# A change to a kernel

A Trainium2 kernel in raw Bass for eight cores. Each change is traced through the code before it is run; then its result is given, and at the end why.

## The inputs

From the reference program:

~~~python
kernel_name = 'mk_vit_tower_d1_tok_img256_r4_15c676'
~~~

The reference program's inputs, by name, type and shape, before any split over the cores:

~~~text
x: float32 [32, 64, 64, 64]
L0_tok_ln_q_w: float32 [64]
L0_tok_ln_q_b: float32 [64]
L0_tok_Wq: float32 [64, 64]
L0_tok_ln_kv_w: float32 [64]
L0_tok_ln_kv_b: float32 [64]
L0_tok_Wkv: float32 [128, 64]
L0_tok_proj_w: float32 [64, 64]
L0_tok_proj_b: float32 [64]
L0_attn_f_in_proj_w: float32 [256, 64]
L0_attn_f_in_proj_b: float32 [256]
L0_attn_f_x_proj_w: float32 [384, 128]
L0_attn_f_x_proj_b: float32 [384]
L0_attn_f_dt_bias: float32 [128]
L0_attn_f_A_log: float32 [128, 16]
L0_attn_f_D_skip: float32 [128]
L0_attn_f_out_proj_w: float32 [64, 128]
L0_attn_f_out_proj_b: float32 [64]
L0_attn_b_in_proj_w: float32 [256, 64]
L0_attn_b_in_proj_b: float32 [256]
L0_attn_b_x_proj_w: float32 [384, 128]
L0_attn_b_x_proj_b: float32 [384]
L0_attn_b_dt_bias: float32 [128]
L0_attn_b_A_log: float32 [128, 16]
L0_attn_b_D_skip: float32 [128]
L0_attn_b_out_proj_w: float32 [64, 128]
L0_attn_b_out_proj_b: float32 [64]
L0_attn_norm_w: float32 [64]
L0_attn_norm_b: float32 [64]
L0_attn_conv_w: float32 [64, 1, 3]
L0_attn_conv_b: float32 [64]
L0_ffn_gate_w: float32 [64, 16]
L0_ffn_gate_b: float32 [16]
L0_ffn_w1: float32 [16, 64, 128]
L0_ffn_w2: float32 [16, 64, 128]
L0_ffn_w3: float32 [16, 128, 64]
~~~

## The kernel

This version passes the check below. Parts that the changes do not touch are left out, as marked.

~~~python
from contextlib import contextmanager
import concourse.bass as bass
from concourse import mybir
F32 = mybir.dt.float32
F16 = mybir.dt.float16
BF16 = mybir.dt.bfloat16
ALU = mybir.AluOpType
ACT = mybir.ActivationFunctionType
AX = mybir.AxisListType
CORES = 8
BATCH, C, SIDE, STRIDE, HEADS = 32 // CORES, 64, 64, 4, 8
T = (SIDE // STRIDE) ** 2
N = STRIDE * STRIDE
PIX = N * T
HALVES = 2
STEPS = BATCH // HALVES
COLS = STEPS * T
DI, SN = 128, 16
SP = DI // HEADS
EXPERTS, HID = 16, 128
EPS = 1e-5
BANK = 512
CH = 2 * BANK
KCH = PIX // CH
RUNS = [("f", 0), ("f", 1), ("b", 0), ("b", 1)]
WIDE = HALVES * T
LANDINGS, DECAYS, STATES, HIDDENS, ACTS = 8, 8, 16, 4, 4
PAIRS = N // 2
PIECES = [(k, 2) for k in range(0, N - 2, 2)] + [(N - 2, 1), (N - 1, 1)]
PICKS = HALVES * T // 128
PE_AT = [
    {"skip": 0, "xi": 0, "dtp": 1, "b": 2, "c": 2},
    {"skip": 1, "out": 0, "variance": 0, "xi": 1, "dtp": 2, "b": 3, "c": 3},
    {"skip": 1, "out": 0, "variance": 0, "xi": 1, "dtp": 2, "b": 3, "c": 3},
    {"skip": 1, "out": 0, "centre": 1, "variance": 1, "gate": 2, "turn": 4},
]
ACT_AT = [
# ... lines 38 to 62 stand in the diff
         ("lnq_w", 1), ("lnq_b", 1), ("lnkv_w", 1), ("lnkv_b", 1), ("proj_b", 1)]
for _d in "fb":
    PARTS += [(_d + "_win", 512), (_d + "_wx", 384), (_d + "_wo", 128 if _d == "f" else 64), (_d + "_alog", 16), (_d + "_bxi", 1),
              (_d + "_bz", 1), (_d + "_bdt", 1), (_d + "_dtb", 1), (_d + "_bB", 1), (_d + "_bC", 1),
              (_d + "_skip", 128), (_d + "_bo", 1)]
PARTS += [("norm_w", 1), ("norm_b", 1), ("conv_w", 3), ("conv_b", 1), ("gate", 32), ("gate_b", 16), ("rank", 16)]
AT, _n = {}, 0
for _name, _w in PARTS:
    AT[_name] = (_n, _w)
    _n += _w
PACKED = _n
EARLY = AT["f_win"][0]
class Core:
    def __init__(self, nc):
        self.nc = nc
        self.sems = {}
        self.weights_in = nc.alloc_semaphore("weights_in")
        self.out_written = nc.alloc_semaphore("out_written")
        self.pack = nc.alloc_sbuf_tensor("pack", [128, PACKED], F32)
        self.bsel = nc.alloc_sbuf_tensor("bsel", [128, 4 * 128], F16)
        self.rsel = nc.alloc_sbuf_tensor("rsel", [96, 4 * 128], BF16)
        self.psel = nc.alloc_sbuf_tensor("psel", [128, 4 * 128], BF16)
# ... lines 85 to 87 left out
        self.cols = nc.alloc_sbuf_tensor("cols", [128, 16], F32)
        self.neg_a = nc.alloc_sbuf_tensor("neg_a", [128, 2 * SP], F32)
        self.h = nc.alloc_sbuf_tensor("h", [128, COLS], F32)
        self.x = nc.alloc_sbuf_tensor("x_norm", [128, COLS], F32)
        self.wo_centred = nc.alloc_sbuf_tensor("wo_centred", [128, C], F32)
        self.w_raw = nc.alloc_sbuf_tensor("w_raw", [128, 2 * EXPERTS * HID], F32)
        self.ident = nc.alloc_sbuf_tensor("ident", [128, 128], F32)
        self.w3 = nc.alloc_sbuf_tensor("w3", [128, EXPERTS * C], F32)
        self.arena_words = 39200
        self.arena = nc.alloc_sbuf_tensor("arena", [128, self.arena_words], F32)
        self.psum = nc.alloc_psum_tensor("psum", [128, 8 * BANK], F32)
        self.used = 0
    def p(self, name, i=0, w=None):
        at, width = AT[name]
# ... lines 102 to 107 left out
    def stage(self):
        self.used, self.sems = 0, {}
# ... lines 110 to 113 left out
    def take(self, words, dtype=F32):
        at, self.used = self.used, self.used + words
        assert self.used <= self.arena_words, self.used
        view = self.arena[:, at:at + words]
        return view if dtype == F32 else view.bitcast(dtype)
    def bank(self, b, n=1):
        return self.psum[:, b * BANK:(b + n) * BANK]
def attention_and_tower(core, xin, params, bsel, rsel, psel, weights, out):
    nc, p, S = core.nc, core.p, core.sem
    xt = [core.take(PIX) for _ in range(STEPS)]
    scaled = core.take(3 * 128)
    xsq = core.take(PIX)
    kq = core.take(PIX)
    mean_t = core.take(8 * T)
    v = [core.take(PIX) for _ in range(STEPS)]
    rf, rf_sq, q_musq, q_rstd, q, av_sum = (core.take(T) for _ in range(6))
    musq = core.take(CH)
    rstd = [core.take(CH) for _ in range(2)]
    prob = [core.take(CH) for _ in range(STEPS)]
    gain = core.take(CH)
    hi = core.take(CH // 2, F16)
    prob16 = core.take(CH // 2, F16)
    top, den, rden = (core.take(TQ) for _ in range(3))
    slot = [core.bank(0, 2), core.bank(2, 2)]
    rows = core.bank(4, 2)
    small = core.bank(6)
    qb = core.bank(7)
    folds, fold_cols, late_folds = core.bank(4), core.bank(5), qb[:, T:]
    fold_out = small[:, 0:1]
    core.used = 0
    t = Tower(core)
    tower_sem = lambda name: core.sem("tower_" + name)
    q_bias, o_bias = core.cols[:, 0:1], core.cols[:, 2:3]
# ... lines 147 to 158 left out
        at = slot_uses.index((kind, s, c)) - 2
        return None if at < 0 else (S(slot_freed[slot_uses[at][0]]), KCH * slot_uses[at][1] + slot_uses[at][2] + 1)
    def chunk(c):
        return slice(c * CH, (c + 1) * CH)
    with nc.Block() as block:
        @block.sync
        def _(sp):
            def load_pixels(s):
                for c in range(KCH):
                    sp.dma_start(xt[s][:, chunk(c)], xin[s][:, chunk(c)]).then_inc(S(f"x_in{s}_{c}"), 16)
# ... lines 169 to 175 left out
            for kept, source in zip((core.w_raw, core.ident, core.w3), weights):
                sp.dma_start(kept[:, :], source).then_inc(core.weights_in, 16)
            tower_sync(sp, core, t, tower_sem, out)
        @block.gpsimd
        def _(pool):
            def mean(s, par):
                for c in range(KCH):
                    pool.wait_ge(S(f"x_in{s}_{c}"), 16)
                pool.wait_ge(S("rf_sum"), s)
                x = xt[par]
                pool.tensor_tensor(mean_t, x[:, 0:8 * T], x[:, 8 * T:16 * T], ALU.add).then_inc(S("mean_part"), 1)
                for i, n in enumerate((4, 2)):
                    pool.wait_ge(S("mean_part"), 3 * s + i - 2)
                    pool.tensor_tensor(mean_t[:, 0:n * T], mean_t[:, 0:n * T], mean_t[:, n * T:2 * n * T], ALU.add)\
# ... lines 190 to 193 left out
                pool.tensor_tensor(rf, mean_t[:, 0:T], mean_t[:, T:2 * T], ALU.add).then_inc(S("rf_sum"), 1)
            def weigh_prob(s):
                pool.wait_ge(S("s_exp"), s + 1)
                pool.tensor_tensor(gain, prob[s], rstd[s], ALU.mult).then_inc(S("gain"), 1)
                pool.wait_ge(S("gain"), s + 1)
                pool.wait_ge(S("inv_den"), s + 1)
                pool.tensor_tensor(by_n(prob[s]), by_n(gain), bcast_n(rden, N), ALU.mult).then_inc(S("prob"), 1)
            def halve_early(s, c):
                pool.wait_ge(S("av"), KCH * s + c + 1)
                early = by_n(v[s])[:, :, c * TQ:(c + 1) * TQ]
                pool.tensor_tensor(early[:, 0:8], early[:, 0:8], early[:, 8:16], ALU.add).then_inc(S("av_half"), 1)
# ... lines 205 to 210 left out
            pool.memset(by_seq(t.decay)[:, :, 0:1], 0.0).then_inc(tower_sem("starts"), 1)
# ... lines 212 to 215 left out
        def _(act):
            def pre_x(s, c):
                if s > 0 and c == 0:
                    act.wait_ge(S("sum_x2"), s)
                act.wait_ge(S(f"x_in{s}_{c}"), 16)
                act.activation(xsq[:, chunk(c)], xt[s][:, chunk(c)], ACT.Square).then_inc(S("x_sq"), 1)
            def pre_rf(s):
                act.wait_ge(S("rf_sum"), s + 1)
                act.activation(rf_sq, rf, ACT.Square, scale=1.0 / N).then_inc(S("rf_sq"), 1)
# ... lines 225 to 228 left out
            def pre_q_square(s):
                act.wait_ge(S("q_stats"), s + 1)
                act.activation(q_musq, small[:, 0:T], ACT.Square, scale=1.0 / N).then_inc(S("q_musq"), 1)
            def pre_q_rstd(s):
# ... lines 233 to 235 left out
                act.activation(q_rstd, q_rstd, ACT.Exp, scale=-0.5).then_inc(S("q_rstd"), 1)
            def pre_x_square(s):
# ... lines 238 to 240 left out
                act.activation(musq, rows, ACT.Square).then_inc(S("x_musq"), 1)
            def pre_x_rstd(s, par):
# ... lines 243 to 245 left out
                act.activation(rstd[par], rstd[par], ACT.Exp, scale=-0.5).then_inc(S("x_rstd"), 1)
            def v_out(s, c):
                act.wait_ge(S("v_mm"), KCH * s + c + 1)
                act.activation(v[s][:, c * CH:(c + 1) * CH], slot_of("v", s, c), ACT.Copy).then_inc(S("v_out"), 1)
# ... lines 250 to 252 left out
            def prob_high(s):
# ... lines 254 to 256 left out
                act.activation(hi, prob[s], ACT.Copy).then_inc(S("prob_hi"), 1)
# ... lines 258 to 290 left out
            act.activation(core.neg_a[:, SP:2 * SP], p("b_alog"), ACT.Exp).then_inc(S("a_exp"), 1)
# ... lines 292 to 309 left out
        def _(dve):
            def mean_first(c):
# ... lines 312 to 316 left out
                dve.tensor_tensor(mean_t[:, 0:CH], xt[0][:, chunk(0)] if c == 1 else mean_t[:, 0:CH],
                                  xt[0][:, chunk(c)], ALU.add).then_inc(S("mean_first"), 1)
            def mean_last():
# ... lines 320 to 323 left out
                dve.tensor_tensor(rf, mean_t[:, 0:T], mean_t[:, T:2 * T], ALU.add).then_inc(S("rf_sum"), 1)
            def scale_weights():
# ... lines 326 to 328 left out
                dve.tensor_scalar(scaled[:, 256:384], p("wv"), p("lnkv_w"), None, ALU.mult).then_inc(S("fold_scaled"), 1)
            def fold():
# ... lines 331 to 335 left out
                dve.tensor_scalar(core.cols[:, 0:1], fold_cols[:, 0:1], C ** -0.5, None, ALU.mult).then_inc(S("folded"), 1)
            def fold_out_bias():
                dve.wait_ge(S("bias_o_mm"), 1)
                dve.tensor_tensor(core.cols[:, 2:3], fold_out, p("proj_b"), ALU.add).then_inc(S("bias_o"), 1)
            def fold_late():
# ... lines 341 to 350 left out
                dve.tensor_scalar(core.neg_a[:, :], core.neg_a[:, :], -1.0, None, ALU.mult).then_inc(S("folded"), 1)
            def pre_q_var(s):
                dve.wait_ge(S("q_musq"), s + 1)
                dve.tensor_tensor(q_rstd, small[:, T:2 * T], q_musq, ALU.subtract).then_inc(S("q_var"), 1)
            def pre_q(s):
                dve.wait_ge(S("q_rstd"), s + 1)
                dve.wait_ge(S("q_mm"), s + 1)
                dve.tensor_tensor(qb[:, 0:T], qb[:, 0:T], q_rstd, ALU.mult).then_inc(S("q_scaled"), 1)
            def pre_x(s, par):
                dve.wait_ge(S("sum_x2"), s + 1)
                dve.wait_ge(S("x_musq"), s + 1)
                dve.tensor_tensor(rstd[par], rows, musq, ALU.subtract).then_inc(S("x_var"), 1)
# ... lines 363 to 371 left out
            def split_prob(s):
# ... lines 373 to 375 left out
                dve.scalar_tensor_tensor(prob16, hi, p("dup"), prob[s], ALU.mult, ALU.add).then_inc(S("prob16"), 1)
            def weigh_v(s, c):
# ... lines 378 to 381 left out
                dve.tensor_tensor(quarter, by_n(slot_of("p", s, c)), quarter, ALU.mult).then_inc(S("av"), 1)
# ... lines 383 to 389 left out
            def halve_first(s):
                dve.wait_ge(S("av"), KCH * (s + 1))
                late = by_n(v[s])[:, :, EARLY_HALVES[s] * TQ:T]
                dve.tensor_tensor(late[:, 0:8], late[:, 0:8], late[:, 8:16], ALU.add).then_inc(S("av_part"), 1)
                dve.wait_ge(S("av_half"), sum(EARLY_HALVES[0:s + 1]))
            def finish(s):
                dve.wait_ge(S("o_mm"), s + 1)
                dve.wait_ge(S("h_base"), s + 1)
                cols = core.h[:, bass.ds(s * T, T)]
                dve.tensor_tensor(cols, qb[:, T:2 * T], cols, ALU.add).then_inc(S("h_out"), 1)
            def scale_scores(s):
                dve.wait_ge(S("scores"), s + 1)
                dve.wait_ge(S("x_rstd"), s + 1)
                dve.tensor_tensor(prob[s], rows, rstd[s], ALU.mult).then_inc(S("s_scaled"), 1)
# ... lines 404 to 406 left out
            def centre_scores(s):
                dve.wait_ge(S("s_max"), s + 1)
                dve.tensor_tensor(by_n(prob[s]), by_n(prob[s]), bcast_n(top, N), ALU.subtract).then_inc(S("s_centred"), 1)
            def sum_exp(s):
                dve.wait_ge(S("s_exp"), s + 1)
                dve.tensor_reduce(den, prob[s].rearrange("p (n t) -> p t n", n=N), AX.X, ALU.add).then_inc(S("s_den"), 1)
# ... lines 413 to 477 left out
        def _(pe):
            def quarters(weights, source):
                for half in range(2):
                    for g in range(4):
                        view = by_n(source)[:, half * 8:half * 8 + 8, g * TQ:(g + 1) * TQ]
                        mm = pe.matmul(rows[32 * g:32 * g + 32, half * BANK:(half + 1) * BANK], weights, view,
                                       start=True, stop=True)
                return mm
# ... lines 486 to 492 left out
            def fold_out_bias():
                pe.wait_ge(S("q_var"), 1)
                pe.matmul(fold_out, p("proj"), core.cols[:, 1:2], start=True, stop=True).then_inc(S("bias_o_mm"), 1)
            def fold_late():
# ... lines 497 to 500 left out
                for i, at in ((1, 0), (2, 256)):
                    mm = pe.matmul(late_folds[:, C + i:C + i + 1], p("b_win", at, 128), p("norm_b"), start=True, stop=True)
                mm.then_inc(S("late_fold_mm"), 1)
# ... lines 504 to 514 left out
            def pre_sum(s, par):
                pe.wait_ge(S("folded"), 1)
                for c in range(KCH):
                    pe.wait_ge(S(f"x_in{s}_{c}"), 16)
# ... lines 519 to 525 left out
            def project(weights, source, dst):
                for b in range(2):
                    mm = pe.matmul(dst[:, b * BANK:(b + 1) * BANK], weights, source[:, b * BANK:(b + 1) * BANK],
                                   start=True, stop=True)
                return mm
            def project_k(s, c):
                pe.wait_ge(S(f"x_in{s}_{c}"), 16)
                pe.wait_ge(*slot_before("k", s, c))
                project(core.wk[:, :], xt[s][:, chunk(c)], slot_of("k", s, c)).then_inc(S("k_mm"), 1)
            def project_v(s, c):
                if s == 0 and c == 0:
                    pe.wait_ge(S("folded"), 1)
                if s == 0:
                    pe.wait_ge(S(f"x_in{s}_{c}"), 16)
# ... lines 540 to 590 left out
            project_v(1, 3)
            tower_first(3)
            tower_first(4)
            spread_prob(1, 0)
            spread_prob(1, 1)
            tower_first(5)
            spread_prob(1, 2)
            spread_prob(1, 3)
            tower_first(6)
            finish(1)
            tower_rest()
# ... lines 602 to 609 stand in the diff
        self.soft, self.dt, self.dx, self.rest = (take(WIDE) for _ in range(4))
        self.parts = [take(WIDE // 2, BF16) for _ in range(3)]
        self.rows = [take(4 * WIDE // 2, BF16)]
        self.decay = take(DECAYS * WIDE)
        for pair in (self.xi, self.zs, self.bm, self.cm):
            pair.append(take(WIDE))
# ... lines 616 to 624 stand in the diff
        self.turned = [take(T) for _ in range(2)]
        self.act_h = [take(WIDE) for _ in range(ACTS)]
        self.hidden = [take(WIDE) for _ in range(HIDDENS)]
        self.dx_bank = core.bank(0, 4)
        self.dt_rows = [core.nc.dram_tensor(f"dt_rows{r}", (DI, WIDE), F32).ap() for r in range(len(RUNS))]
        self.y_bank = [core.bank(b) for b in (4, 5)]
        self.low_bank = core.bank(6)
        self.high_bank = core.bank(7)
        self.z_bank = [self.y_bank[1]] + [self.high_bank] * 3
        self.b_bank = [self.y_bank[0]] + [self.high_bank] * 3
        self.h1_bank = [core.bank(b) for b in (0, 1)]
        self.h2_bank = [core.bank(b) for b in (2, 3, 6, 7)]
        self.d_rows = [core.nc.dram_tensor(f"d_rows{j}", (EXPERTS, WIDE), F32).ap() for j in range(2)]
    def norm_banks(self, i):
        if i in (0, 1, 5):
            bank = {0: self.y_bank[0], 1: self.high_bank, 5: self.y_bank[1]}[i]
            return bank[:, 0:T], bank[:, T:2 * T]
        return self.low_bank[:, 0:T], self.high_bank[:, 0:T]
    def out_bank(self, r):
        return self.y_bank[1] if r == 3 else self.low_bank
    def route_banks(self, j):
        bank = self.y_bank[j]
        return bank[:, 0:PICKS * EXPERTS], bank[0:HALVES * EXPERTS, T:2 * T]
    def route_tiles(self, j):
        w = PICKS * EXPERTS
        bank = self.y_bank[j]
        score, key, sent = (bank[:, w * i:w * (i + 1)] for i in (1, 2, 3))
        top, weight, ratio = (bank[:, 3 * T // 2 + PICKS * i:3 * T // 2 + PICKS * (i + 1)] for i in range(3))
        return score, key, sent, top, weight, ratio
def half(view, j):
    return view[:, j * T:(j + 1) * T]
def wide(view, n, w):
    at = n * WIDE % view.shape[-1]
    return view[:, at:at + w * WIDE]
def by_seq(view):
    return view.rearrange("p (s t) -> p s t", t=T)
def tower_tensor(pe, core, t, S):
    p, x, h = core.p, core.x[:, :], core.h[:, :]
    def centre(i):
        j = i % 2
        if i < 2:
            pe.wait_ge(core.sem("h_out"), j + 1)
# ... lines 667 to 670 left out
        pe.matmul(t.norm_banks(i)[0], p("center"), half(h, j), start=True, stop=True).then_inc(S("centred"), 1)
    def variance(i):
# ... lines 673 to 675 left out
        pe.matmul(t.norm_banks(i)[1], p("mean"), t.square[i % 2], start=True, stop=True).then_inc(S("variance"), 1)
    def project_in(r, name):
        d, j = RUNS[r]
        pe.wait_ge(S("x_ready"), r + 1)
        if r == 1:
            pe.wait_ge(S("c_out"), 1)
        at, bank = {"xi": (0, t.low_bank), "z": (256, t.z_bank[r])}[name]
        for q in range(HALVES):
            mm = pe.matmul(bank[:, q * T:(q + 1) * T], p(d + "_win", at + 128 * q, 128), half(x, j), start=True, stop=True)
        mm.then_inc(S(f"{name}_mm"), 1)
    def project_xi(r, name):
        d, _ = RUNS[r]
        i, bank, freed = {"dtp": (0, t.low_bank, "xi"), "b": (1, t.b_bank[r], "z" if r else "xi"), "c": (2, t.low_bank, "dt_relu")}[name]
        pe.wait_ge(S(freed), r + 1)
        pe.matmul(bank, p(d + "_wx", 128 * i, 128), t.xi[r % 2], start=True, stop=True).then_inc(S(f"{name}_mm"), 1)
    def spread_dx(r, i):
        for k in (2 * i, 2 * i + 1):
            n = SP * r + k
# ... lines 694 to 697 left out
                pe.wait_ge(core.sem("av"), KCH * STEPS)
            if k == 4:
                pe.wait_ge(S("dx_rows"), 48 * (r + 1))
            if n >= 4:
                pe.wait_ge(S("scan"), n - 3)
            if k < 4:
                for part in range(3):
                    mm = pe.matmul(wide(t.dx_bank, n, 1), core.psel[:, 128 * k:128 * k + 128], t.parts[part],
                                   start=(part == 0), stop=(part == 2))
                mm.then_inc(S("dx_mm"), 1)
                continue
            pe.matmul(wide(t.dx_bank, n, 1), core.rsel[:, 128 * j:128 * j + 128],
                      t.rows[r % 2][0:96, m * WIDE:(m + 1) * WIDE], start=True, stop=True).then_inc(S("dx_mm"), 1)
    def skip(r):
        d, _ = RUNS[r]
# ... lines 713 to 716 left out
        if r >= 2:
            pe.wait_ge(S("gated"), r - 1)
        pe.matmul(t.y_bank[r % 2], p(d + "_skip"), t.xi[r % 2], start=True, stop=False)
    def sum_states(r, j, first=0, last=3):
        quad = 4 * r + j
        pe.wait_ge(S("ch"), SP * r + 4 * j + last + 1)
        for m in range(first, last + 1):
            mm = pe.matmul(t.y_bank[r % 2][32 * m:32 * m + 32, :], p("ysel", 32 * j, 32),
                           wide(t.state, 4 * quad + m, 1), start=False, stop=(j == 3))
        if last == 3:
            mm.then_inc(S("y_mm"), 1)
    def project_out(r):
        d, j = RUNS[r]
        pe.wait_ge(S("gated"), r + 1)
        if r < 3:
            pe.wait_ge(S("c_out"), min(r + 2, 4))
        weights = core.wo_centred[:, :] if d == "f" else p("b_wo")
        for q in range(HALVES):
            mm = pe.matmul(t.out_bank(r)[64 * q:64 * q + 64, 0:T], weights, t.gate[:, q * T:(q + 1) * T],
                           start=True, stop=True)
        mm.then_inc(S("centred" if d == "f" else "o_mm"), 1)
    def gate_logits(j):
        pe.wait_ge(S("x_ready"), 5 + j)
        for i in range(T // 128):
            mm = pe.matmul(t.route_banks(j)[0][:, 32 * i:32 * i + 32], x[:, j * T + 128 * i:j * T + 128 * i + 128],
# ... lines 742 to 747 stand in the diff
        mm.then_inc(S("turned"), 1)
# ... lines 749 to 766 stand in the diff
        if e == 0:
            pe.wait_ge(S("turned_out"), j + 1)
        for q in range(HALVES):
            mm = pe.matmul(t.y_bank[j][64 * q:64 * q + 64, 0:T], core.w3[:, 64 * e:64 * e + 64],
                           t.hidden[n % HIDDENS][:, q * T:(q + 1) * T], start=(e == 0), stop=(e == EXPERTS - 1))
        mm.then_inc(S("expert_mm"), 1)
    def first(k):
        if k == 0:
            centre(0)
        if k == 1:
            variance(0)
        if k == 2:
            project_in(0, "xi")
# ... lines 780 to 788 left out
    def rest():
        project_in(0, "z")
        centre(1)
        variance(1)
        for r in range(4):
# ... lines 794 to 798 left out
            for k in range(PAIRS):
# ... lines 800 to 807 left out
                if k == at.get("out"):
                    project_out(r - 1)
                if k == at.get("centre"):
                    centre(4)
                if k == at.get("variance"):
                    variance(r + 1)
                if k == at.get("gate"):
                    gate_logits(0)
                if k == at.get("turn"):
                    turn_dispatch(0)
                if k == at.get("xi"):
                    project_in(r + 1, "xi")
                    project_in(r + 1, "z")
                for name in ("dtp", "b", "c"):
                    if k == at.get(name):
                        project_xi(r + 1, name)
        for e in range(EXPERTS):
            expert_in(0, e)
            if e == PE_LAST["states"]:
                sum_states(3, 3, 0, 1)
                sum_states(3, 3, 2, 2)
            if e == PE_LAST["states"] + 1:
# ... lines 830 to 832 left out
            if e == PE_LAST["out"]:
                project_out(3)
            if e == PE_LAST["centre"]:
                centre(5)
            if e == PE_LAST["variance"]:
                variance(5)
            if e == PE_LAST["gate"]:
                gate_logits(1)
            if e == PE_LAST["turn"]:
                turn_dispatch(1)
        for e in range(EXPERTS):
            expert_in(1, e)
            expert_out(EXPERTS + e - LAG)
        for n in range(2 * EXPERTS - LAG, 2 * EXPERTS):
            expert_out(n)
    return first, rest
def tower_chain(engine, t, S):
    def add_dt(r):
        engine.wait_ge(S("dt_ln"), r + 1)
        engine.wait_ge(S("dt_relu"), r + 1)
        engine.tensor_tensor(t.dt, t.dt, t.soft, ALU.add).then_inc(S("dt"), 1)
    def times_xi(r):
        engine.wait_ge(S("dt"), r + 1)
        engine.wait_ge(S("xi"), r + 1)
        if r >= 1:
            engine.wait_ge(S("dx_part"), 3 * r)
        engine.tensor_tensor(t.dx, t.dt, t.xi[r % 2], ALU.mult).then_inc(S("dx"), 1)
    def part_rest(r):
        engine.wait_ge(S("dx_part"), 3 * r + 1)
        engine.tensor_tensor(t.rest, t.dx, t.parts[0], ALU.subtract).then_inc(S("dx_rest"), 1)
    def part_low(r):
        engine.wait_ge(S("dx_part"), 3 * r + 2)
        engine.tensor_tensor(t.parts[2], t.rest, t.parts[1], ALU.subtract).then_inc(S("dx_part"), 1)
    return add_dt, times_xi, part_rest, part_low
def tower_scalar(act, core, t, S):
    p, x = core.p, core.x[:, :]
    def square(i):
        act.wait_ge(S("centred"), i + 1)
        if i >= 2:
            act.wait_ge(S("variance"), i - 1)
        bias = core.cols[:, 5:6] if i in (2, 3) else 0.0
        act.activation(t.square[i % 2], t.norm_banks(i)[0], ACT.Square, bias=bias).then_inc(S("squares"), 1)
    def inverse_root(i):
        act.wait_ge(S("variance"), i + 1)
        if i >= 2:
            act.wait_ge(S("x_ready"), i - 1)
        act.activation(t.rstd[i % 2], t.norm_banks(i)[1], ACT.Ln, bias=EPS).then_inc(S("rstd_ln"), 1)
        act.wait_ge(S("rstd_ln"), i + 1)
        act.activation(t.rstd[i % 2], t.rstd[i % 2], ACT.Exp, scale=-0.5).then_inc(S("rstd"), 1)
    def silu_xi(r):
        d, _ = RUNS[r]
# ... lines 884 to 887 left out
        act.activation(t.xi[r % 2], t.low_bank, ACT.Silu, bias=p("f_bxi") if d == "f" else core.cols[:, 6:7])\
           .then_inc(S("xi"), 1)
    def silu_z(r):
        d, _ = RUNS[r]
        act.wait_ge(S("z_mm"), r + 1)
        if r >= 2:
            act.wait_ge(S("gated"), r - 1)
        act.activation(t.zs[r % 2], t.z_bank[r], ACT.Silu, bias=p("f_bz") if d == "f" else core.cols[:, 7:8])\
           .then_inc(S("z"), 1)
    def softplus(r):
        b_dt = core.cols[:, 3:4] if RUNS[r][0] == "f" else core.cols[:, 4:5]
# ... lines 899 to 907 left out
        act.activation(t.soft, t.soft, ACT.Exp, scale=-1.0).then_inc(S("dt_exp"), 1)
        act.wait_ge(S("dt_exp"), r + 1)
        act.activation(t.soft, t.soft, ACT.Ln, bias=1.0).then_inc(S("dt_ln"), 1)
    def plain(r, name, out, bank):
        d, _ = RUNS[r]
# ... lines 913 to 915 left out
        act.activation(out, bank, ACT.Identity, bias=p(f"{d}_b{name.upper()}")).then_inc(S(f"{name}_out"), 1)
    def part_high(r):
        act.wait_ge(S("dx"), r + 1)
        if r >= 1:
            act.wait_ge(S("dx_rows"), 48 * r)
            act.wait_ge(S("dx_mm"), SP * (r - 1) + 4)
        act.activation(t.parts[0], t.dx, ACT.Copy).then_inc(S("dx_part"), 1)
    def part_middle(r):
        act.wait_ge(S("dx_rest"), r + 1)
        act.activation(t.parts[1], t.rest, ACT.Copy).then_inc(S("dx_part"), 1)
    def decay(r, i):
        for k in (2 * i, 2 * i + 1):
            n = SP * r + k
            if k % 2 == 0:
                act.wait_ge(S(f"dt_in{n % LANDINGS}"), 16 * (n // LANDINGS + 1))
            if n >= DECAYS:
                act.wait_ge(S("scan"), n - DECAYS + 1)
            if n == 0:
                act.wait_ge(S("starts"), 1)
            at = SP * (r // 2) + 4 * (k % 4) + k // 4
            act.activation(by_seq(wide(t.decay, n, 1))[:, :, 1:T], by_seq(wide(t.landing, n, 1))[:, :, 1:T], ACT.Exp,
                           scale=core.neg_a[:, at:at + 1]).then_inc(S("decay"), 1)
    def gelu():
        act.preload_act_table_set("gelu_and_others")
# ... lines 940 to 953 stand in the diff
    def dispatch_out(j):
        act.wait_ge(S("turned"), j + 1)
        act.activation(t.turned[j][0:HALVES * EXPERTS, :], t.route_banks(j)[1], ACT.Copy).then_inc(S("turned_out"), 1)
    def silu_hidden(n):
        act.wait_ge(S("h1_mm"), n + 1)
        if n >= ACTS:
            act.wait_ge(S("hidden"), n - ACTS + 1)
        act.activation(t.act_h[n % ACTS], t.h1_bank[n % 2], ACT.Silu).then_inc(S("h1_act"), 1)
    def split(r):
        plain(r, "b", t.bm[r % 2], t.b_bank[r])
# ... lines 964 to 973 stand in the diff
        if k == 1:
            inverse_root(0)
        if k == 2:
            act.preload_act_table_set("silu_and_others")
            silu_xi(0)
            act.preload_act_table_set("natural_log_exp_and_others")
        if k == 3:
            softplus(0)
        if k == 4:
            plain(0, "b", t.bm[0], t.b_bank[0])
            part_high(0)
            plain(0, "c", t.cm[0], t.low_bank)
            part_middle(0)
    def rest():
        for r in range(4):
            for k in range(PAIRS):
                decay(r, k)
                at = ACT_AT[r]
                if k == at.get("square"):
                    square(r + 1)
                if k == at.get("root"):
                    inverse_root(r + 1)
                if k == at.get("silu"):
                    act.preload_act_table_set("silu_and_others")
                    if r == 0:
                        silu_z(0)
                    silu_xi(r + 1)
                    silu_z(r + 1)
                    act.preload_act_table_set("natural_log_exp_and_others")
                if k == at.get("softplus"):
# ... lines 1004 to 1016 stand in the diff
            if e == ACT_LAST["square"]:
                square(5)
            if e == ACT_LAST["root"]:
# ... lines 1020 to 1027 stand in the diff
                dispatch_out(1)
        for e in range(EXPERTS):
            silu_hidden(EXPERTS + e)
    return first, rest
def tower_gpsimd(pool, core, t, S):
    add_dt, times_xi, part_rest, part_low = tower_chain(pool, t, S)
    def times_c(r, k, w):
        n = SP * r + k
        pool.wait_ge(S("scan"), n + w)
        if k == 0:
# ... lines 1038 to 1047 stand in the diff
    def weigh_act(n):
        pair = n // 2
        if n % EXPERTS == 0:
            pool.wait_ge(S("d_first"), 16 * (n // EXPERTS + 1))
        else:
            pool.wait_ge(S(f"d_in{pair % 4}"), 16 * (pair // 4 + 1))
        pool.wait_ge(S("h1_act"), n + 1)
        part = t.act_h[n % ACTS]
        pool.tensor_tensor(part, part, wide(t.landing, n, 1), ALU.mult).then_inc(S("act_d"), 1)
    for r in range(4):
        at = POOL_AT[r]
        for i, (k, w) in enumerate(PIECES):
            times_c(r, k, w)
            if i == at.get("dt"):
                add_dt(r + 1)
                times_xi(r + 1)
            if i == at.get("rest"):
                part_rest(r + 1)
            if i == at.get("low"):
# ... lines 1067 to 1074 stand in the diff
    add_dt, times_xi, part_rest, part_low = tower_chain(dve, t, S)
    p, x, h = core.p, core.x[:, :], core.h[:, :]
    def scale(i):
        dve.wait_ge(S("rstd"), i + 1)
        j = i % 2
        out, bias = half(x, j), 0.0
        if i in (2, 3):
            out, bias = half(x, j)[:, ::-1], core.cols[:, 5:6]
        dve.scalar_tensor_tensor(out, t.norm_banks(i)[0], bias, t.rstd[i % 2], ALU.add, ALU.mult)\
           .then_inc(S("x_ready"), 1)
    def inject(r, i):
        n = SP * r + 2 * i
# ... lines 1087 to 1089 left out
        pair = wide(t.dx_bank, n, 2).rearrange("p (k c) -> p k c", c=WIDE)
        dve.tensor_tensor(pair, pair, t.bm[r % 2].unsqueeze(1).to_broadcast([128, 2, WIDE]), ALU.mult).then_inc(S("inject"), 2)
    def scan(r, k, w):
        n = SP * r + k
        dve.wait_ge(S("decay"), n + w)
        dve.wait_ge(S("inject"), n + w)
        if n >= STATES and n % 4 == 0:
            dve.wait_ge(S("y_mm"), (n - STATES) // 4 + 1)
        dve.tensor_tensor_scan(wide(t.state, n, w), wide(t.decay, n, w), wide(t.dx_bank, n, w), 0.0, ALU.mult, ALU.add)\
           .then_inc(S("scan"), w)
    def gated(r):
# ... lines 1101 to 1104 left out
        dve.tensor_tensor(t.gate, t.y_bank[r % 2], t.zs[r % 2], ALU.mult).then_inc(S("gated"), 1)
    def convolve():
        dve.wait_ge(S("x_ready"), 2)
        dve.tensor_scalar(t.conv, x, p("conv_w", 1, 1), None, ALU.mult).then_inc(S("conv"), 1)
        dve.wait_ge(S("conv"), 1)
        after, before = by_seq(t.conv)[:, :, 1:T], by_seq(t.conv)[:, :, 0:T - 1]
        dve.scalar_tensor_tensor(after, by_seq(x)[:, :, 0:T - 1], p("conv_w", 0, 1), after, ALU.mult, ALU.add)\
           .then_inc(S("conv"), 1)
        dve.wait_ge(S("conv"), 2)
        dve.scalar_tensor_tensor(before, by_seq(x)[:, :, 1:T], p("conv_w", 2, 1), before, ALU.mult, ALU.add)\
           .then_inc(S("conv"), 1)
    def add_backward(r):
        j = r - 2
        dve.wait_ge(S("o_mm"), j + 1)
# ... lines 1119 to 1131 stand in the diff
    def mark(instruction):
        picks[0] += 1
        instruction.then_inc(S("route"), 1)
    def rows(view):
        return view.rearrange("p (w e) -> p w e", e=EXPERTS)
    def spread(view):
        return view.unsqueeze(2).to_broadcast([128, PICKS, EXPERTS])
    def const(view):
        return view.unsqueeze(1).to_broadcast([128, PICKS, EXPERTS])
    def logits(j):
        dve.wait_ge(S("logits_mm"), j + 1)
        mark(dve.tensor_tensor(rows(t.route_tiles(j)[0]), rows(t.route_banks(j)[0]), const(p("gate_b")), ALU.add))
    def pick_top(j, best, hot):
        score, key = t.route_tiles(j)[0:2]
        after()
        mark(dve.tensor_reduce(best, rows(score), AX.X, ALU.max))
        after()
        mark(dve.tensor_tensor(rows(key), rows(score), spread(best), ALU.is_equal))
        after()
        mark(dve.tensor_tensor(rows(key), rows(key), const(p("rank")), ALU.mult))
        after()
        mark(dve.tensor_reduce(t.pick, rows(key), AX.X, ALU.max))
        after()
        mark(dve.tensor_tensor(rows(hot), rows(key), spread(t.pick), ALU.is_equal))
    def pick_first(j):
        score, _, _, top, _, _ = t.route_tiles(j)
        pick_top(j, t.top, t.first)
        mark(dve.tensor_reduce(top, rows(score), AX.X, ALU.max))
    def pick_second(j):
        score, _, _, top, _, _ = t.route_tiles(j)
        after()
        mark(dve.scalar_tensor_tensor(score, t.first, -3e38, score, ALU.mult, ALU.add))
        pick_top(j, t.second_top, t.second)
        after()
        dve.tensor_tensor(t.gap, t.second_top, top, ALU.subtract).then_inc(S("gap"), 1)
    def weigh(j):
        _, _, sent, _, weight, ratio = t.route_tiles(j)
        dve.wait_ge(S("ratio"), j + 1)
        mark(dve.tensor_scalar(weight, t.gap, -0.5, 0.5, ALU.mult, ALU.add))
        mark(dve.tensor_scalar(ratio, t.gap, 0.5, 0.5, ALU.mult, ALU.add))
        after()
        mark(dve.tensor_tensor(rows(sent), rows(t.first), spread(weight), ALU.mult))
        after()
        mark(dve.tensor_tensor(rows(t.second), rows(t.second), spread(ratio), ALU.mult))
    def sum_dispatch(j):
        sent = t.route_tiles(j)[2]
        after()
        if j:
            dve.wait_ge(S("turned"), j)
        dve.tensor_tensor(t.dispatch, sent, t.second, ALU.add).then_inc(S("dispatch"), 1)
    def gate_hidden(n):
        dve.wait_ge(S("h2_mm"), n + 1)
        dve.wait_ge(S("act_d"), n + 1)
        if n >= HIDDENS:
            dve.wait_ge(S("expert_mm"), n - HIDDENS + 1)
        dve.tensor_tensor(t.hidden[n % HIDDENS], t.h2_bank[n % 4], t.act_h[n % ACTS], ALU.mult).then_inc(S("hidden"), 1)
    def add_experts(j):
        dve.wait_ge(S("expert_mm"), EXPERTS * (j + 1))
        dve.tensor_tensor(half(h, j), t.y_bank[j][:, 0:T], half(h, j), ALU.add).then_inc(S("y_added"), 1)
    def first(k):
        if k == 0:
            scale(0)
        if k == 1:
            add_dt(0)
            times_xi(0)
        if k == 2:
            part_rest(0)
        if k == 3:
            part_low(0)
        if k == 4:
            inject(0, 0)
    def rest():
        for r in range(4):
            at = DVE_AT[r]
            for k in range(PAIRS):
                if r > 0 or k > 0:
                    inject(r, k)
                if k == at.get("gated"):
                    gated(r - 1)
                if k == at.get("scale"):
                    scale(r + 1)
                if k == at.get("conv"):
                    convolve()
                if k == at.get("second"):
                    pick_second(0)
                for piece, w in PIECES:
                    if piece // 2 == k:
                        scan(r, piece, w)
                if k == at.get("add"):
                    add_backward(2)
                if k == at.get("logits"):
                    logits(0)
                    pick_first(0)
# ... lines 1225 to 1232 stand in the diff
            if e == DVE_LAST["add"]:
                add_backward(3)
            if e == DVE_LAST["scale"]:
                scale(5)
            if e == DVE_LAST["logits"]:
                logits(1)
                pick_first(1)
            if e == DVE_LAST["second"]:
                pick_second(1)
# ... lines 1242 to 1249 stand in the diff
            if e == LAG + 1:
                add_experts(0)
        add_experts(1)
    return first, rest
def tower_sync(sp, core, t, S, out):
    def save_dt(r):
        sp.wait_ge(S("dt"), r + 1)
        sp.dma_start(t.dt_rows[r], t.dt).then_inc(S("dt_saved"), 16)
    def land_dt(r, i):
        n = SP * r + 2 * i
        j, m = divmod(2 * i, 4)
# ... lines 1261 to 1264 left out
        heads = t.dt_rows[r][32 * j:32 * j + 32, :].rearrange("(h m) c -> h (m c)", m=4)[:, m * WIDE:(m + 2) * WIDE]
        sp.dma_start(wide(t.landing, n, 2), heads.unsqueeze(0).to_broadcast([SN, HEADS, 2 * WIDE]))\
          .then_inc(S(f"dt_in{n % LANDINGS}"), 16)
    def stack_dx(r):
        if r >= 2:
            sp.wait_ge(S("dx_mm"), SP * (r - 1))
        for i in range(3):
            sp.wait_ge(S("dx_part"), 3 * r + i + 1)
            sp.dma_start(t.rows[r % 2][32 * i:32 * i + 32, :].rearrange("r (m c) -> r m c", m=4), t.parts[i])\
# ... lines 1274 to 1281 left out
    def save_d(j):
        sp.wait_ge(S("turned_out"), j + 1)
        sp.dma_start(t.d_rows[j].rearrange("e (q t) -> q e t", q=HALVES), t.turned[j][0:HALVES * EXPERTS, :])\
          .then_inc(S("d_saved"), 16)
    def land_d(j, i):
        pair = EXPERTS // 2 * j + i
        if i == 0:
            sp.wait_ge(S("d_saved"), 16 * (j + 1))
        if pair == 0:
            sp.wait_ge(S("decay"), SP * 4)
        if pair >= 4:
            sp.wait_ge(S("act_d"), 2 * (pair - 4) + 2)
        if i == 0:
            for e, landed in ((0, "d_first"), (1, f"d_in{pair % 4}")):
                sp.dma_start(wide(t.landing, 2 * pair + e, 1), t.d_rows[j][e:e + 1, :].to_broadcast([128, WIDE]))\
# ... lines 1297 to 1300 left out
        sp.dma_start(wide(t.landing, 2 * pair, 2), flat.unsqueeze(0).to_broadcast([128, 2 * WIDE]))\
          .then_inc(S(f"d_in{pair % 4}"), 16)
    for j in range(2):
        save_d(j)
        for i in range(EXPERTS // 2):
            land_d(j, i)
    for j in range(2):
        sp.wait_ge(S("y_added"), j + 1)
        sp.dma_start(half(out, j), half(core.h[:, :], j)).then_inc(core.out_written, 16)
    sp.wait_ge(core.out_written, 32)
def program(nc, xin, params, bsel, rsel, psel, ident, wmoe, w3, out):
    core = Core(nc)
    with core.stage():
        attention_and_tower(core, xin, params, bsel, rsel, psel, (wmoe, ident, w3), out)
def kernel(**inputs):
# ... lines 1316 to 1318 left out
    I = {k: np.asarray(v) for k, v in inputs.items()}
# ... lines 1320 to 1341 left out
    def ph(w):
        return w.reshape((HEADS, SP) + w.shape[1:]).swapaxes(0, 1).reshape((DI,) + w.shape[1:])
# ... lines 1344 to 1355 left out
    for d in "fb":
        a = {k[len("L0_attn_f_"):]: v for k, v in I.items() if k.startswith(f"L0_attn_{d}_")}
# ... lines 1358 to 1361 left out
        rows = np.concatenate([xd(xp[:DI]), nh(xp[DI:2 * DI]), nh(xp[2 * DI:])])
        pieces |= {d + "_win": np.concatenate([top(xi_w), bottom(xi_w), top(z_w), bottom(z_w)], 1),
                   d + "_wx": xd(rows.T), d + "_wo": np.concatenate([ph(a["out_proj_w"].T).T] * 2) if d == "f" else ph(a["out_proj_w"].T),
                   d + "_alog": a["A_log"].reshape(HEADS, SP, SN).transpose(2, 0, 1).reshape(SN * HEADS, SP),
# ... lines 1366 to 1369 left out
    conv = I["L0_attn_conv_w"].reshape(C, 3)
    pieces |= {"norm_w": both(I["L0_attn_norm_w"]), "norm_b": both(I["L0_attn_norm_b"]),
               "conv_w": np.concatenate([conv, conv]), "conv_b": both(I["L0_attn_conv_b"]),
               "gate": diag(I["L0_ffn_gate_w"]), "gate_b": np.tile(I["L0_ffn_gate_b"].reshape(1, -1), (128, 1)),
               "rank": np.tile(np.arange(EXPERTS, 0, -1).astype(f32).reshape(1, -1), (128, 1))}
    params = np.concatenate([pieces[name] for name, _ in PARTS], 1).astype(f32)
    x = I["x"].reshape(CORES, HALVES, STEPS, C, T // 16, STRIDE, 16, STRIDE)
# ... lines 1377 to 1393 left out
~~~

## The check

Each version is built for the chip and then run in the instruction-level simulator with its race detector on. The run must end, and the outputs must be finite and agree with the reference within bounds. A version can fail by a data race, a semaphore race, a deadlock, NaN or inf, wrong values, a read of memory that it has not written, or a refusal by the build. The simulator fills memory that was never written with NaN and refuses most reads of bytes that still belong to an earlier tile.

## Change 1, to the kernel above

~~~diff
--- before.py
+++ after.py
@@ -38,25 +38,25 @@
     {"square": 1, "root": 1, "silu": 2, "softplus": 3, "parts": 5},
     {"square": 3, "root": 3, "silu": 3, "softplus": 4, "parts": 6},
     {"square": 3, "root": 3, "silu": 3, "softplus": 4, "parts": 6},
-    {"high_weights": (0, 1, 2, 3), "square": 4, "root": 4},
+    {"square": 4, "root": 4},
 ]
 DVE_AT = [
     {"scale": 1, "conv": 2},
     {"gated": 1, "scale": 2},
     {"gated": 1, "scale": 2},
-    {"gated": 1, "add": 1, "scale": 3, "logits": 3, "second": 4, "weights": 4, "tokens": 5},
+    {"gated": 1, "add": 1, "scale": 3, "logits": 3, "second": 4, "weights": 4},
 ]
 POOL_AT = [
     {"dt": 2, "rest": 3, "low": 4},
     {"dt": 2, "rest": 3, "low": 4, "conv": 0},
     {"dt": 2, "rest": 3, "low": 4},
-    {"low_weights": (0, 1, 2, 3)},
+    {},
 ]
 PE_LAST = {"states": 0, "out": 1, "centre": 2, "variance": 3, "gate": 5, "turn": 9}
-ACT_LAST = {"square": 2, "root": 3, "tokens": 6, "ratio": 7, "dispatch": 9}
+ACT_LAST = {"square": 2, "root": 3, "ratio": 7, "dispatch": 9}
 LAG = 3
 EARLY_HALVES = (3, 2)
-DVE_LAST = {"gated": 0, "add": 1, "scale": 4, "logits": 4, "second": 5, "weights": 7, "tokens": 9}
+DVE_LAST = {"gated": 0, "add": 1, "scale": 4, "logits": 4, "second": 5, "weights": 7}
 TQ = T // 4
 PARTS = [("mean", 128), ("sum_c", 32), ("sum_d", 32), ("center", 128), ("ysel", 128), ("dup", 1),
          ("wq", 128), ("wk", 128), ("wv", 128), ("proj", 128),
@@ -602,8 +602,8 @@
 class Tower:
     def __init__(self, core):
         take = core.take
-        self.w_high, self.w_low = (take(EXPERTS * HID, F16) for _ in range(2))
         self.landing = take(LANDINGS * WIDE)
+        self.state = take(STATES * WIDE)
         self.square = [take(T) for _ in range(2)]
         self.rstd = [take(T) for _ in range(2)]
         self.xi, self.zs, self.bm, self.cm = ([take(WIDE)] for _ in range(4))
@@ -616,9 +616,6 @@
         self.rows.append(take(4 * WIDE // 2, BF16))
         self.conv = take(COLS)
         self.gate = take(WIDE)
-        self.state = take(STATES * WIDE)
-        self.x16_high = take(T // 2, F16)
-        self.tokens = [take(WIDE // 2, F16) for _ in range(2)]
         self.first, self.second = (take(PICKS * EXPERTS) for _ in range(2))
         self.top, self.pick, self.second_top, self.gap = (take(PICKS) for _ in range(4))
         self.dispatch = take(PICKS * EXPERTS)
@@ -742,6 +739,8 @@
                            p("gate"), start=True, stop=True)
         mm.then_inc(S("logits_mm"), 1)
     def turn_dispatch(j):
+        if j == 0:
+            pe.wait_ge(core.weights_in, 48)
         pe.wait_ge(S("dispatch"), j + 1)
         for i in range(T // 128):
             mm = pe.transpose(t.route_banks(j)[1][:, 128 * i:128 * i + 128], t.dispatch[:, 32 * i:32 * i + 32], core.ident[:, :])
@@ -749,18 +748,23 @@
     def expert_in(j, e):
         n = EXPERTS * j + e
         if e == 0:
-            pe.wait_ge(S("tokens"), 3 * j + 3)
+            pe.wait_ge(S("x_ready"), 5 + j)
         if n == 0:
-            pe.wait_ge(S("w_split"), len(POOL_AT[3]["low_weights"]))
-            pe.wait_ge(S("scan"), SP * 4 - 2)
-        for which, bank, name, used in ((0, t.h1_bank, "h1_mm", "h1_act"), (1, t.h2_bank, "h2_mm", "hidden")):
+            pe.wait_ge(core.weights_in, 48)
+            pe.wait_ge(S("scan"), SP * 4)
+        if n >= 2:
+            pe.wait_ge(S("h1_act"), n - 1)
+        if n >= 4:
+            pe.wait_ge(S("hidden"), n - 3)
+        banks = (t.h1_bank[n % 2], t.h2_bank[n % 4])
+        for which, q in ((0, 0), (1, 1), (0, 1), (1, 0)):
             at = (which * EXPERTS + e) * HID
-            if n == 0 and which == 1:
-                pe.wait_ge(S("scan"), SP * 4)
-            if n >= len(bank):
-                pe.wait_ge(S(used), n - len(bank) + 1)
-            pe.matmul(bank[n % len(bank)], t.w_high[:, at:at + HID], t.tokens[j], start=True, stop=False)
-            pe.matmul(bank[n % len(bank)], t.w_low[:, at:at + HID], t.tokens[j], start=False, stop=True).then_inc(S(name), 1)
+            side = slice(64 * q, 64 * q + 64)
+            mm = pe.matmul(banks[which][:, q * T:(q + 1) * T], core.w_raw[side, at:at + HID], x[side, j * T:(j + 1) * T],
+                           start=True, stop=True)
+            if (which, q) == (0, 1):
+                mm.then_inc(S("h1_mm"), 1)
+        mm.then_inc(S("h2_mm"), 1)
     def expert_out(n):
         j, e = divmod(n, EXPERTS)
         pe.wait_ge(S("hidden"), n + 1)
@@ -940,14 +944,6 @@
         act.wait_ge(S("conv"), 3)
         act.activation(t.conv, t.conv, ACT.Gelu, bias=p("conv_b")).then_inc(S("conv_gelu"), 1)
         act.preload_act_table_set("natural_log_exp_and_others")
-    def tokens_high(j):
-        act.wait_ge(S("x_ready"), 5 + j)
-        if j:
-            act.wait_ge(S("tokens"), 3)
-        act.activation(t.x16_high, half(x, j), ACT.Copy).then_inc(S("x16_high"), 1)
-        for q in range(HALVES):
-            act.activation(t.tokens[j][0:64, q * T:(q + 1) * T], x[64 * q:64 * q + 64, j * T:(j + 1) * T], ACT.Copy)\
-               .then_inc(S("tokens"), 1)
     def ratio_tanh(j):
         act.wait_ge(S("gap"), j + 1)
         act.activation(t.gap, t.gap, ACT.Tanh, scale=0.5).then_inc(S("ratio"), 1)
@@ -964,10 +960,6 @@
         part_high(r)
         plain(r, "c", t.cm[r % 2], t.low_bank)
         part_middle(r)
-    def high_weights(i, n):
-        cols = slice(i * 2 * EXPERTS * HID // n, (i + 1) * 2 * EXPERTS * HID // n)
-        act.wait_ge(core.weights_in, 48)
-        act.activation(t.w_high[:, cols], core.w_raw[:, cols], ACT.Copy).then_inc(S("w_high"), 1)
     def first(k):
         if k == 0:
             square(0)
@@ -1004,13 +996,10 @@
                     softplus(r + 1)
                 if k == at.get("parts"):
                     split(r + 1)
-                if k in at.get("high_weights", ()):
-                    high_weights(k, len(at["high_weights"]))
             if r == 0:
                 gelu()
         act.preload_act_table_set("silu_and_others")
         ratio_tanh(0)
-        tokens_high(0)
         dispatch_out(0)
         for e in range(EXPERTS):
             silu_hidden(e)
@@ -1020,8 +1009,6 @@
                 act.preload_act_table_set("natural_log_exp_and_others")
                 inverse_root(5)
                 act.preload_act_table_set("silu_and_others")
-            if e == ACT_LAST["tokens"]:
-                tokens_high(1)
             if e == ACT_LAST["ratio"]:
                 ratio_tanh(1)
             if e == ACT_LAST["dispatch"]:
@@ -1038,10 +1025,6 @@
             pool.wait_ge(S("c_out"), r + 1)
         part = wide(t.state, n, w).rearrange("p (k c) -> p k c", c=WIDE)
         pool.tensor_tensor(part, part, t.cm[r % 2].unsqueeze(1).to_broadcast([128, w, WIDE]), ALU.mult).then_inc(S("ch"), w)
-    def low_weights(i, n):
-        cols = slice(i * 2 * EXPERTS * HID // n, (i + 1) * 2 * EXPERTS * HID // n)
-        pool.wait_ge(S("w_high"), i + 1)
-        pool.tensor_tensor(t.w_low[:, cols], core.w_raw[:, cols], t.w_high[:, cols], ALU.subtract).then_inc(S("w_split"), 1)
     def add_conv():
         pool.wait_ge(S("conv_gelu"), 1)
         pool.tensor_tensor(core.h[:, :], core.h[:, :], t.conv, ALU.add).then_inc(S("conv_added"), 1)
@@ -1067,8 +1050,6 @@
                 part_low(r + 1)
             if i == at.get("conv"):
                 add_conv()
-            if i in at.get("low_weights", ()):
-                low_weights(i, len(at["low_weights"]))
     for n in range(2 * EXPERTS):
         weigh_act(n)
 def tower_vector(dve, core, t, S):
@@ -1119,13 +1100,6 @@
         dve.wait_ge(S("conv_added"), 1)
         dve.scalar_tensor_tensor(half(h, j), t.out_bank(r)[:, 0:T][:, ::-1], p("b_bo"), half(h, j), ALU.add, ALU.add)\
            .then_inc(S("h_out"), 1)
-    def tokens_low(j):
-        dve.wait_ge(S("x16_high"), j + 1)
-        for q in range(HALVES):
-            rows = slice(64 * q, 64 * q + 64)
-            low = dve.tensor_tensor(t.tokens[j][64:128, q * T:(q + 1) * T], x[rows, j * T:(j + 1) * T],
-                                    t.x16_high[rows, :], ALU.subtract)
-        low.then_inc(S("tokens"), 1)
     picks = [0]
     def after():
         dve.wait_ge(S("route"), picks[0])
@@ -1225,8 +1199,6 @@
                 if k == at.get("weights"):
                     weigh(0)
                     sum_dispatch(0)
-                if k == at.get("tokens"):
-                    tokens_low(0)
         for e in range(EXPERTS):
             if e == DVE_LAST["gated"]:
                 gated(3)
@@ -1242,8 +1214,6 @@
             if e == DVE_LAST["weights"]:
                 weigh(1)
                 sum_dispatch(1)
-            if e == DVE_LAST["tokens"]:
-                tokens_low(1)
             gate_hidden(e)
         for e in range(EXPERTS):
             gate_hidden(EXPERTS + e)
~~~

### Trace

1. The hunks, in order.
- Schedule tables: the `high_weights`, `low_weights` and `tokens` entries go.
- `Tower.__init__`: `w_high`, `w_low`, `x16_high` and `tokens` go; `state` moves to just after `landing`.
- `turn_dispatch`: new wait `weights_in` 48 for j = 0.
- `expert_in`: four fp32 matmuls with K = 64 on `core.w_raw` and `x`; the waits change.
- ACT: `tokens_high`, `high_weights` and their calls go. Pool: `low_weights` goes. DVE: `tokens_low` goes.

2. Arithmetic of `expert_in`. The old tokens held the high part of x in partitions 0:64 and the low part in 64:128, the high part multiplied by rows 0-63 of `w_high` and `w_low`, the low part by rows 64-127. So `w_raw` must hold the weights in both halves. The new product for half q is `w_raw[64q:64q+64].T @ x[64q:64q+64, jT:(j+1)T]` into columns qT..qT+255. That is the same function, in fp32. Both operands start at partition 0 or 64, and the output has 256 columns inside one bank. Values close.

3. Waits of `expert_in`. For n = 0: `scan` 64 covers dx banks 0 to 3. n = 62 used bank 2 and n = 63 used bank 3. For n = 2: `h1_act` ≥ 1. n = 4: `h1_act` ≥ 3, `hidden` ≥ 1. n = 31: `h1_act` ≥ 30, `hidden` ≥ 28. These equal n - len + 1. `x_ready` ≥ 5 + j covers `scale(4)` and `scale(5)`, which write the two column halves. `h1_mm` sits on (0, 1), the last write to the h1 bank. `h2_mm` sits on (1, 0), the last write to the h2 bank. MATMULs complete in program order by the Trainium skill's TensorE page, so both signals cover their banks.

4. Is there a row-tile collision? The order is h1 from rows 0-63, h2 from rows 64-127, h1 from rows 64-127, h2 from rows 0-63. The PSUM page warns that different row tiles may not write one bank at the same time. Neighbours in issue order use different banks. The third matmul uses the same rows as the second, so it follows the second one's streaming, when the first, which started earlier with equal length, has also streamed. The fourth starts after the third, hence after the second. The alternation keeps the two writes to a bank apart, though no semaphore does.

5. Does `scan` 64 deadlock before `sum_states(3, 3, ...)`? Scan n = 60 needs `y_mm` ≥ (60 - 16)/4 + 1 = 12, which is the end of run 2. Scans 61 to 63 need no later `y_mm`. At k = 4 DVE waits for `ratio`, which ACT issues after decay 63. That needs `scan` ≥ 56, and DVE has issued scans up to 58 by then. No cycle.

6. Identity and w3. `turn_dispatch(0)` now waits 48 = 3 × 16 itself, replacing the order that came through ACT's `high_weights`. The later w3 read is on PE, behind the same wait. Closed.

7. Arena, in 4-byte words: T = 256, PIX = 4096, WIDE = 512. The attention part holds xt0 0-4096, xt1 4096-8192, scaled to 8576, xsq to 12672, kq to 16768, mean_t to 18816, v[0] 18816-22912, v[1] 22912-27008, then small tiles.
- Old tower: w_high/w_low 0-4096, landing 4096-8192, square 8192, rstd 8704, xi..cm 9216-11264, soft..rest to 13312, parts to 14080, rows[0] to 15104, decay 15104-19200, second pairs to 21248, rows[1] to 22272, conv, gate to 23296, state 23296-31488.
- New tower: landing 0-4096, state 4096-12288, and everything from square to gate is 4096 higher. square 12288, rstd 12800, xi 13312, soft 15360, parts 17408, rows[0] 18176-19200, decay 19200-23296, second pairs to 25344, gate ends at 27392.
The total falls, so space is no issue. What matters is which attention buffers are live when the tower starts, since both parts overlay one arena.

8. Landing on xt0: its DMAs depend on `dt` of run 0, which depends on `h_out` 1, so step 0 is over. State on xt1 and xsq: scans are in DVE's `rest`; PE has run `project_v(1, 3)` before `finish(1)`. rstd and xi on kq: is kq still needed for step 1 scores? `centre(0)` writes `y_bank[0]`, bank 4, which is half of `rows`, where the scores land. So PE must have the step 1 scores behind it. The middle of the PE order is left out, but the bank use supports this. rows[0] reaches 384 words into v[0], dead after `h_out` 1.

9. Decay writes by ACT. n = 0..3 lie at 19200-21248, inside v[0]. n = 7 lies at 22784-23296, partly in v[1]. `square(1)` at k = 1 waits for `centred` 2, hence `h_out` 2, before n = 4 and later. Closed for ACT.

10. Who else writes decay? `pool.memset(by_seq(t.decay)[:, :, 0:1], 0.0)` writes sixteen columns, 19200 + 256k. For k = 14 that is 22784, in v[0]. For k = 15 it is 23040, in v[1] at offset 128: n = 0, t = 128. In the old layout the last one was 15104 + 3840 = 18944, in v[0] at offset 128, and none touched v[1].

11. Is v[1] at offset 128 live then? `v_out(1, 0)` on ACT writes v[1] 0-1023. `weigh_v(1, 2)` on DVE multiplies t = 128..191 in place and raises `av` to 7. `halve_first(1)` takes t from `EARLY_HALVES[1] * TQ` = 128 and reads that word. Pool's last printed attention work is `halve_early(1, 1)`, which waits only for `av` ≥ 6 and touches t = 64..127. So even with the memset after every printed Pool task of step 1, nothing printed orders it after `weigh_v(1, 2)` or `halve_first(1)`. The old targets (kq, mean_t, v[0]) were already dead at that point without such a wait. The lines just before the memset are left out; the diff does not touch them.

12. Consequence: a Pool write of 0 against DVE accesses of the same word, with no semaphore between. A zero landing between `v_out` and the halving would also lose one term of the sum, but the detector meets the unordered pair first.

13. Weighing: the new matmuls, semaphore counts, weight waits and space hold. The row-tile pair in one bank is a minor risk. The main fault is decay's +4096 shift, which puts the sixteenth memset column in the live v[1]. The forecast is a data race; the remaining doubt is an unprinted wait ahead of that memset.

Verdict before the run: it fails with a data race (chance of passing: 32 in 100).

### Result

The version failed with a data race.

~~~text
RaceCondition: Single-core race (core 0)
READ(arena) without proper synchronization with prior op WRITE(arena) which is Pool instruction #17, but this READ is only synchronized with Pool instructions through #16.
Prior Instruction I-243 :  PL Memset wait:S[h_out]>=1 out=[dt.float32@arena_set+19200:[[39200, 128], [256, 16]]] mode=Const constant=0  update:S[tower_starts]++1
Current Instruction I-1094 : DVE TensorTensor wait:S[a_mm]>=7 out=[dt.float32@arena_set+23040:[[39200, 128], [256, 16], [1, 64]]] in=[dt.float32@psum_set:[[4096, 128], [1, 1024]], dt.float32@arena_set+23040:[[39200, 128], [256, 16], [1, 64]]] op=AluOpType.mult  update:S[av]++1
~~~

## Trying a fix

Steps 10 and 11 found it: Pool's memset, waiting only for `h_out` 1, writes arena word 23040, which DVE's `weigh_v(1, 2)` reads at `a_mm` 7. A repair must return decay to 15104. Moving only state would put `square` on live xt1, so late-written tiles fill 4096-8192.

~~~diff
--- before.py
+++ after.py
@@ -604,5 +604,8 @@
         take = core.take
         self.landing = take(LANDINGS * WIDE)
-        self.state = take(STATES * WIDE)
+        second_pairs = [take(WIDE) for _ in range(4)]
+        second_rows = take(4 * WIDE // 2, BF16)
+        self.conv = take(COLS)
+        self.gate = take(WIDE)
         self.square = [take(T) for _ in range(2)]
         self.rstd = [take(T) for _ in range(2)]
@@ -612,9 +615,8 @@
         self.rows = [take(4 * WIDE // 2, BF16)]
         self.decay = take(DECAYS * WIDE)
-        for pair in (self.xi, self.zs, self.bm, self.cm):
-            pair.append(take(WIDE))
-        self.rows.append(take(4 * WIDE // 2, BF16))
-        self.conv = take(COLS)
-        self.gate = take(WIDE)
+        for pair, second in zip((self.xi, self.zs, self.bm, self.cm), second_pairs):
+            pair.append(second)
+        self.rows.append(second_rows)
+        self.state = take(STATES * WIDE)
         self.first, self.second = (take(PICKS * EXPERTS) for _ in range(2))
         self.top, self.pick, self.second_top, self.gap = (take(PICKS) for _ in range(4))
~~~

The moved tiles take 2048 + 1024 + 512 + 512 = 4096 words, so `square` through `decay` regain their passing offsets and the memset ends at 18944. The moved tiles lie on xt1 and are written after `project_v(1, 3)`. State takes 19200-27392, written after `finish(1)`. Later tiles stay where change 1 put them. The remaining risks are a left-out reader and the row-tile pairs in `expert_in`, which the first fault may have hidden. Chance of passing: 84 in 100.

The patched version failed with a data race.

~~~text
PsumBankConflict: PSUM bank conflict (core 0): PE WRITE(psum) and the earlier PE WRITE(psum) both use PSUM bank 0, partitions 0-31, and nothing orders them: the earlier instruction is PE instruction #321 and engine PE is only synchronized with PE instructions through #316. PSUM collision: two Tensor Engine matmuls from different row tiles (stationary operands at SBUF partitions 0 and 64, tiling mode 64x128) write the same PSUM bank quadrant (partitions 0-127 and 0-127) without ordering. The PE array runs different row tiles of one tiling mode concurrently; on trn2 this is NRT error 1004 (PSUM_COLLISION) at 4 or more fp32 columns per matmul and silently wrong sums at 1-2 columns. Order the two with a semaphore wait, or put them on different banks. (neuron-cc's scheduler fences such pairs, in a pass concourse does not run; Tile serializes the accesses to each PSUM bank.)
[cut]
~~~

### A second try, on top of the first

The arena race is gone; a fault that it hid now shows. In `expert_in`, change 1 writes columns 0-255 of an h1 bank from rows 0-63, then columns 256-511 of that bank from rows 64-127. For even n this is bank 0. PE #321 is likely the first of them at n = 0, and PE is synchronized only through #316. Alternating banks is no ordering, so step 4's reliance on issue order fails. The h2 bank has the same pair, in the order (1, 1), (1, 0). Each later write has to be ordered after its partner. x and `w_raw` fix the row tiles; a completion count per bank kind is one cure. The message is cut after its explanation.

~~~diff
--- before.py
+++ after.py
@@ -763,7 +763,12 @@
             at = (which * EXPERTS + e) * HID
             side = slice(64 * q, 64 * q + 64)
+            part = S(f"h{which + 1}_part")
+            if which != q:
+                pe.wait_ge(part, n + 1)
             mm = pe.matmul(banks[which][:, q * T:(q + 1) * T], core.w_raw[side, at:at + HID], x[side, j * T:(j + 1) * T],
                            start=True, stop=True)
-            if (which, q) == (0, 1):
+            if which == q:
+                mm.then_inc(part, 1)
+            elif which == 0:
                 mm.then_inc(S("h1_mm"), 1)
         mm.then_inc(S("h2_mm"), 1)
~~~

At each n, (0, 0) and (1, 1) raise separate counts to n + 1, and (0, 1) and (1, 0) wait for them, so both banks are ordered. Each wait follows its increment on PE, so no deadlock arises, and no other increment of that count can overtake it. Rewrites of a bank already wait for `h1_act` or `hidden`. Two semaphores are added. A further hidden fault or value bound remains possible, but the printed dependencies support a pass. Chance of passing: 87 in 100.

The patched version passed the check.

The arena race is gone and the second run's bank conflict with it; the patched version was not run on a chip. No run tested the layout hunk against values alone. The waits cure the conflict and give up the overlap of two writes to one bank. "A repair must return decay to 15104" is false as a rule: a Pool wait for `h_out` 2 before the memset would also order that word, provided Pool's own step 1 attention tasks come first, which the left-out lines decide. That "Moving only state would put `square` on live xt1", and that state is "written after `finish(1)`", rest on left-out lines.

## Why change 1 failed

The first rule comes from the code and the first message: two engines touch one word and no wait orders them. The Trainium skill's architecture page calls unsynchronised access to one memory a real hazard. Before the change the memset's last column was at 18944, in `v[0]`, finished at `h_out` ≥ 1. On a chip a zero landing between `v_out` and `weigh_v` would erase one term per partition (not run).

The second rule is in the Trainium skill's PSUM page: different row tiles may not write one bank at the same time, and software has to keep them apart. Completion in program order tells a reader when both writes are done, but does not keep the writes apart while they run. Before the change each h1 or h2 matmul took all 128 rows of its operands, `t.w_high` or `t.w_low` with `t.tokens[j]`, so no two of them came from different row tiles.

The trace in hindsight. The forecast of a data race was right, for the reason in steps 10 and 11. Step 11 left the memset's own wait open; the message prints `h_out` ≥ 1, raised by `finish(0)`, which does not order the memset with `weigh_v(1, 2)`. Step 8 inferred the end of `kq` from bank use and left-out PE lines.

Step 4 was wrong. It saw the row-tile pair, but "The alternation keeps the two writes to a bank apart" rested on a guess about streaming time. The second run refused that pair, so what step 13 called "a minor risk" was a second fault that the first had hidden.

To carry over. When a tile in an overlaid arena is moved or removed, recompute the addresses of every later tile and test its writers, here a strided memset's last column, against the buffers still live at the waits that order each writer. When matmuls from different row tiles of one tiling mode write the same quadrant of one PSUM bank, put a completion wait or an explicit drain between them or give them different banks; issue order does not separate them.
